# A change to a kernel

A Trainium2 kernel in raw Bass. Each change is traced through the code before it is run; then its result is given, and at the end why.

## The inputs

The reference program's inputs, by name, type and shape:

~~~text
x: float32 [8, 112, 256]
ctx_1024: float32 [8, 375, 256]
mask_Bx1xSxS2_bk1: bool [8, 1, 112, 375]
g_xattn: float32 [1]
g_ffn: float32 [1]
L0_xattn_Wq: float32 [256, 256]
L0_xattn_bq: float32 [256]
L0_xattn_Wk: float32 [256, 256]
L0_xattn_bk: float32 [256]
L0_xattn_Wv: float32 [256, 256]
L0_xattn_bv: float32 [256]
L0_xattn_Wo: float32 [256, 256]
L0_xattn_bo: float32 [256]
L0_ffn_W1: float32 [256, 64]
L0_ffn_b1: float32 [64]
L0_ffn_W2: float32 [64, 8]
L0_ffn_b2: float32 [8]
L0_ffn_Wa: float32 [8, 256, 1024]
L0_ffn_Wb: float32 [8, 1024, 256]
~~~

## The kernel

This version passes the check below. Parts that the changes do not touch are left out, as marked.

~~~python
from contextlib import ExitStack
import concourse.bass as bass
from concourse import mybir
F32 = mybir.dt.float32
F16 = mybir.dt.float16
BF16 = mybir.dt.bfloat16
U8 = mybir.dt.uint8
U32 = mybir.dt.uint32
ALU = mybir.AluOpType
ACT = mybir.ActivationFunctionType
AX = mybir.AxisListType
B, SQ, D, SK = 8, 112, 256, 375
NH, HD = 16, 16
DT = D // 128
KC = 3
CK = SK // KC
PAIRS = NH // 2
COUPLES = PAIRS // 2
HP = PAIRS // 2
QUAD = 4 * SQ
KROW = PAIRS * SK + 8
FF, NZ, RH, TOPK = 1024, 8, 64, 3
# ... lines 23 to 28 stand in the diff
PARTS = 8
NPART = NZ * PARTS
RING = 6
PRING = 5
ROUTES = ((0, B - 3), (B - 3, 3))
VC = HD + 1
ST_BANKS = (2, 3)
O_BANK = 5
MISC_BANKS, TAIL_BANKS = (4, 6, 7), (6, 7)
def parts_at(b, slot):
    at = 0
    for i in range(-1, B):
        for j in range(4):
# ... lines 42 to 44 left out
            at += n
    return range(0)
def there(b):
    return 0 <= b < B
# ... lines 49 to 58 stand in the diff
TAIL = (("X2T", B - 2), ("OT", B - 1), ("ON", B - 1), ("OP", B - 1), ("X2T", B - 1), ("H", 1), ("L", 1), ("W", 1))
FREED = {
    "V0": lambda i: ("v_done", 2 * i + 1), "V1": lambda i: ("v_done", 2 * i + 2), "XT": lambda i: ("xt_done", i + 1),
    "X2T": lambda i: ("pooled_done", i + 1), "BO": lambda i: ("bo_ready", 1), "MX0": lambda i: ("ms_done", 2 * i + 1),
# ... lines 63 to 68 left out
class Spare:
# ... lines 70 to 79 left out
        self.at = {name: i for i, name in enumerate(names)}
        self.names, self.banks = names, banks
    def bank(self, name):
        return self.banks[self.at[name]]
    def full(self, name):
        return self.at[name] + 1
# ... lines 86 to 95 left out
class Steps:
    def __init__(self, eng, sem):
        self.eng, self.sem, self.n = eng, sem, 0
    def link(self, ins):
        ins.then_inc(self.sem, 1)
        self.n += 1
        self.eng.wait_ge(self.sem, self.n)
def need(eng, sem, n):
    if n > 0:
        eng.wait_ge(sem, n)
def flamingo_layer(nc, x, ctx, mask, g_xattn, g_ffn, Wq, bq, Wk, bk, Wv, bv, Wo, bo,
                   W1, b1, W2, b2, Wa, Wb, out):
    with ExitStack() as stack:
        def sb(name, shape, dt=F32):
            return stack.enter_context(nc.sbuf_tensor(name, shape, dt))
        def sem(name):
# ... lines 112 to 117 stand in the diff
        wb = sb("wb", [128, NZ * 2 * FT * D], F16)
        stage = sb("stage", [128, RING, PART])
        wqkvo = sb("wqkvo", [128, 4, DT, D])
# ... lines 121 to 127 left out
        b2_r = sb("b2_r", [B, NZ])
        gates = sb("gates", [128, 2])
# ... lines 130 to 151 stand in the diff
        xr = sb("xr", [SQ, 2, D])
        x2 = sb("x2", [SQ, D])
        rows = sb("rows", [SQ, D])
# ... lines 155 to 166 left out
        nmr2 = sb("nmr2", [SQ, 1])
        pooled = sb("pooled", [128, DT, B])
# ... lines 169 to 189 stand in the diff
        wst3 = wqkvo[:, 0:3, :, :].rearrange("p n t d -> p (n t d)").bitcast(F16)
        wst1 = qbd[:, 0, :, :, :].rearrange("p e j f -> p (e j f)")[:, 0:CHUNK]
        ob = [kst_flat[0:SQ, 2 * FF + 2 * D * i:2 * FF + 2 * D * (i + 1)].bitcast(F32) for i in range(2)]
        rb = [xa[:], kst_flat[0:SQ, 2 * FF + 4 * D:2 * FF + 6 * D].bitcast(F32)]
        hT = stage[:].rearrange("p a f -> p (a f)")[:, 0:2 * FT * SQ].bitcast(F16).rearrange("p (a f) -> p a f", a=2)
# ... lines 195 to 204 stand in the diff
                 "wst_done g1_done gelu_done hthi_done htlo_done g2_done y_done r_loaded0 r_loaded1 x2b_loaded0 x2b_loaded1 out_written0 out_written1").split()
# ... lines 206 to 211 stand in the diff
        out_written = [s["out_written0"], s["out_written1"]]
        part_loaded = [s["part_loaded%d" % i] for i in range(RING // 2)]
        def tile(b, g, c):
            return (b * COUPLES + g) * KC + c
# ... lines 216 to 219 left out
        def spare_bank(name):
            return bank[:, spare.bank(name), :]
        def part_dst(k, hl):
            z, q = k // PARTS, k % PARTS
            t = wa if q < 4 else wb
            at = z * (4 * CHUNK) + hl * (2 * CHUNK) + (q % 4) * PART
            return t[:, at:at + PART]
        def full(eng, name):
            eng.wait_ge(s["misc_full"], spare.full(name))
        block = stack.enter_context(nc.Block())
        @block.sync
        def _(sp):
# ... lines 232 to 252 left out
            def write_k(b, t):
                if there(b):
                    sp.wait_ge(s["klo_done"], b * 2 + t + 1)
                    sp.dma_start(k_scr[b, t, :, :, :, :].rearrange("i a j f -> j i a f"),
                                 k_hl[:, t, :, :]).then_inc(k_written[t], 16)
            def read_q(b, h):
                if there(b):
                    sp.wait_ge(s["q_written"], b * 64 + 64)
                    need(sp, s["pe_st"], tile(b - 2, 2 * h + 2, 0))
                    need(sp, s["dve_max"], s1_no(b - 2, 4 * h + 4, 0))
                    run = PAIRS * SQ
                    for e in range(2):
                        sp.dma_start(qbd[64 * e:64 * e + 64, b % 2, e, HP * h:HP * h + HP, :].rearrange("p j f -> p (j f)"),
                                     bass.AP(q_scr.tensor, (b * DT + e) * (HD * 2 * run) + HP * h * SQ,
                                             [[run, 2 * HD], [0, 2], [1, HP * SQ]])).then_inc(kq_in[b % 2][h], 16)
            def read_k(b, h):
                if there(b):
                    need(sp, s["pe_st"], tile(b - 2, 2 * h + 2, 0))
                    need(sp, s["dve_max"], s1_no(b - 2, 4 * h + 4, 0))
                    for e in range(2):
                        sp.wait_ge(k_written[e], b * 16 + 16)
                        for i in range(2):
# ... lines 275 to 280 stand in the diff
                    sp.dma_start(xr[:, b % 2, :], x[b, :, :]).then_inc(xr_loaded[b % 2], 16)
            def store_r(b):
                if there(b):
                    sp.wait_ge(s["res_done"], b + 1)
                    sp.dma_start(r_scr[b, :, :], xr[:, b % 2, :]).then_inc(s["r_written"], 16)
            def store_x2(b):
                if there(b):
                    sp.wait_ge(s["x2lo_done"], b + 1)
                    sp.dma_start(x2_scr[b, :, :], x2T[:].rearrange("p a f -> p (a f)")).then_inc(s["x2_written"], 16)
            def load_r(b):
                sp.wait_ge(s["r_written"], b * 16 + 16)
                sp.dma_start(rb[b % 2], r_scr[b, :, :]).then_inc(r_loaded[b % 2], 16)
            def load_x2(b):
                sp.wait_ge(s["x2_written"], b * 16 + 16)
                sp.dma_start(x2b[:, b % 2, :], x2_scr[b, :, :]).then_inc(x2b_loaded[b % 2], 16)
            def store_index(g):
                sp.wait_ge(s["idx_done"], g + 1)
                b0, n = ROUTES[g]
                sp.dma_start(idx_row[:, b0 * TOPK:(b0 + n) * TOPK], pidx[g][0:n, 0:TOPK]).then_inc(s["idx_loaded"], 16)
            def store_out(b):
                sp.wait_ge(s["y_done"], b + 1)
                sp.dma_start(out[b, :, :], ob[b % 2]).then_inc(out_written[b % 2], 16)
            load_x(0)
            load_ctx(0)
# ... lines 305 to 321 stand in the diff
                    load_r(0)
# ... lines 323 to 330 stand in the diff
            load_r(1)
            store_x2(B - 2)
# ... lines 333 to 344 left out
            for i in range(2):
                sp.wait_ge(out_written[i], 16 * (B // 2))
        @block.gpsimd
        def _(pool):
            g = nc.gpsimd
            chain = Steps(pool, s["pool_chain"])
# ... lines 351 to 362 left out
            def scale_part(k):
                st = stage[:, k % RING, :]
# ... lines 365 to 369 left out
            def norm(ve_, nm_, rstd_, nmr_, ready, n, signal):
                pool.wait_ge(ready, n)
                chain.link(g.tensor_tensor(rstd_[:, :], ve_[:, :], half[0:SQ, :], ALU.pow))
                g.tensor_tensor(nmr_[:, :], nm_[:, :], rstd_[:, :], ALU.mult).then_inc(signal, 1)
# ... lines 374 to 379 left out
            def add_bo(b):
                if there(b):
                    pool.wait_ge(s["bo_ready"], 1)
                    pool.wait_ge(xr_loaded[b % 2], 16 * (b // 2) + 16)
                    g.tensor_tensor(xr[:, b % 2, :], xr[:, b % 2, :], bo_r[0:SQ, :], ALU.add).then_inc(s["xr_ready"], 1)
            chain.link(g.memset(half[:, :], -0.5))
            chain.link(g.memset(ident[:, :], 0.0))
            g.affine_select(out=ident[:, :], in_=ident[:, :], compare_op=ALU.not_equal, fill=1.0,
                            base=0, pattern=[[-1, 128]], channel_multiplier=1).then_inc(s["ident_ready"], 1)
            norm1(0)
# ... lines 390 to 405 stand in the diff
            g.dma_start(b1_c[:, :], b1.rearrange("(p o) -> p o", o=1), allow_slow_non_contiguous=True).then_inc(s["const_loaded"], 16)
            g.dma_start(b2_r[:, :], bass.AP(b2.tensor, 0, [[0, B], [1, NZ]])).then_inc(s["const_loaded"], 16)
            for b in range(-2, B):
                for slot in range(4):
# ... lines 410 to 426 left out
        def _(act):
# ... lines 428 to 430 left out
            a.dma_start(bk_c[:, :], bk.rearrange("(t p) -> p t", p=128), allow_slow_non_contiguous=True).then_inc(s["bk_loaded"], 16)
            a.dma_start(bq_c[:, :], bq.rearrange("(t p) -> p t", p=128), allow_slow_non_contiguous=True).then_inc(s["bq_loaded"], 16)
            a.dma_start(bv_c[:, :], bv.rearrange("(t p) -> p t", p=128), allow_slow_non_contiguous=True).then_inc(s["bv_loaded"], 16)
            a.dma_start(gates[:, 0:1], bass.AP(g_xattn.tensor, 0, [[0, 128], [1, 1]])).then_inc(s["g_loaded"], 16)
            a.dma_start(gates[:, 1:2], bass.AP(g_ffn.tensor, 0, [[0, 128], [1, 1]])).then_inc(s["g_loaded"], 16)
            a.dma_start(wqkvo[:, 3, :, :], view_w(Wo)).then_inc(s["wo_loaded"], 16)
            def exp_tile(b, g, c):
                if there(b):
# ... lines 439 to 445 stand in the diff
                    if b > 0:
                        full(act, ("OT", b - 1))
                    a.activation(o_sb[:, :], bank[:, O_BANK, 0:QUAD], ACT.Copy).then_inc(s["act_o"], 1)
            def xt_copy(b):
                if there(b):
                    name = ("XT", b)
                    full(act, name)
                    a.activation(tT[:, :], spare_bank(name)[:, 0:DT * SQ], ACT.Copy).then_inc(s["xt_done"], 1)
            def ot_copy(b):
                if there(b):
                    name = ("ON", b)
                    full(act, name)
                    a.activation(tT[:, :], spare_bank(name)[:, 0:DT * SQ], ACT.Copy).then_inc(s["ot_done"], 1)
            def x2_hi(b):
                if there(b):
                    name = ("X2T", b)
                    full(act, name)
                    need(act, s["x2_written"], b * 16)
                    a.activation(x2T[:, 0, :], spare_bank(name)[:, 0:DT * SQ], ACT.Copy).then_inc(s["x2hi_done"], 1)
            def mask_bias(b):
                if there(b):
# ... lines 467 to 473 stand in the diff
                    a.activation(xa[:, :], xa[:, :], ACT.Identity, bias=nmr[:, :], scale=rstd[:, :]).then_inc(s["xn_done"], 1)
            def normed2(b):
                if there(b):
                    act.wait_ge(s["ln2_rstd"], b + 1)
                    need(act, s["res_done"], b)
                    if b > 0:
                        full(act, ("X2T", b - 1))
                    a.activation(x2[:, :], xr[:, b % 2, :], ACT.Identity, bias=nmr2[:, :], scale=rstd2[:, :]).then_inc(s["x2_done"], 1)
            def v_copy(b, half_):
# ... lines 483 to 492 stand in the diff
                act.wait_ge(s["gates_ready"], 1)
                act.wait_ge(s["wo_loaded"], 16)
                wo = wqkvo[:, 3, :, :].rearrange("p t n -> p (t n)")
                a.activation(wo, wo, ACT.Copy, scale=tgate[:, 0:1]).then_inc(s["wo_scaled"], 1)
            def max_copy(b, h):
# ... lines 498 to 511 stand in the diff
                    full(act, name)
                    need(act, s["q_written"], b * 64)
                    for t in range(DT):
                        a.activation(q_hl[:, t, 0, :], spare_bank(name)[:, t * SQ:(t + 1) * SQ], ACT.Identity,
                                     bias=bq_c[:, t:t + 1]).then_inc(s["qhi_done"], 1)
            def k_hi(b, t):
                if there(b):
# ... lines 519 to 521 left out
                    a.activation(k_hl[:, t, 0, :], spare_bank(name)[:, 0:SK], ACT.Identity, bias=bk_c[:, t:t + 1]).then_inc(s["khi_done"], 1)
            def w_hi(k):
                if 0 <= k < NPART:
                    act.wait_ge(s["scaled"], k + 1)
                    a.activation(part_dst(k, 0), stage[:, k % RING, :], ACT.Copy).then_inc(s["hi_done"], 1)
            def route_hidden(g):
# ... lines 528 to 530 left out
                a.activation(h_s[:, 0:n], spare_bank(("H", g))[0:RH, 0:n], ACT.Tanh, bias=b1_c[:, :], scale=1.0 / SQ).then_inc(s["h_act"], 1)
            def route_exp(g):
                n = ROUTES[g][1]
                act.wait_ge(s["nmx_done"], g + 1)
                a.activation(ez[0:n, :], lg[0:n, :], ACT.Exp, bias=nmx[0:n, :], accum_out=zs[0:n, :]).then_inc(s["e_done"], 1)
# ... lines 536 to 538 left out
            a.activation(wq, wq, ACT.Copy, scale=HD ** -0.5).then_inc(s["wq_scaled"], 1)
            for b in range(-2, B):
                n, m, o = b + 1, b + 2, b - 1
                exp_tile(b, 0, 0)
# ... lines 543 to 554 stand in the diff
                exp_tile(b, 1, 0)
                exp_tile(b, 1, 1)
                exp_tile(b, 1, 2)
                if b == -2:
                    act.wait_ge(s["bq_loaded"], 16)
# ... lines 560 to 568 stand in the diff
                    route_exp(0)
                exp_tile(b, 2, 0)
# ... lines 571 to 583 stand in the diff
                if b == -2:
                    tanh_gates()
                if b == B - 2:
                    route_hidden(0)
            def hidden(u):
                act.wait_ge(s["wbc_done"], 1 if u // TOPK < ROUTES[1][0] else 2)
                need(act, s["g2_done"], u - 1)
                for hf in range(2):
# ... lines 592 to 594 left out
                    a.activation(h_w[:, cols], bank[:, 2 * (u % 2) + hf, 0:QUAD], ACT.Gelu_apprx_tanh, scale=1.0 / WSCALE).then_inc(s["gelu_done"], 1)
                    act.wait_ge(s["gelu_done"], 2 * u + hf + 1)
                    a.activation(hT[:, u % 2, cols], h_w[:, cols], ACT.Copy, scale=wbc[:, u:u + 1]).then_inc(s["hthi_done"], 1)
# ... lines 598 to 617 left out
        def _(dve):
            v = nc.vector
            st = Steps(dve, s["dve_step"])
            def row_max(b, p):
# ... lines 622 to 640 stand in the diff
                st.link(v.bn_aggr(mv_[:, :], stat_[:, :]))
                st.link(v.tensor_scalar(nm_[:, :], mv_[:, 0:1], -1.0, None, ALU.mult))
                v.tensor_scalar(ve_[:, :], mv_[:, 1:2], EPS, None, ALU.add).then_inc(ready, 1)
            def ln1_stats(b):
                if there(b):
                    dve.wait_ge(s["x_loaded"], b * 16 + 16)
                    layernorm_stats(xa[:, :], stat, mv, ve, nm, s["ln1_var"])
            def cx_copy(b):
# ... lines 649 to 655 stand in the diff
                    v.scalar_tensor_tensor(out=k_hl[:, t, 1, :], in0=spare_bank(("K%d" % t, b))[:, 0:SK], scalar=bk_c[:, t:t + 1],
                                           in1=k_hl[:, t, 0, :], op0=ALU.add, op1=ALU.subtract).then_inc(s["klo_done"], 1)
            def q_lo(b):
                if there(b):
                    name = ("Q", b)
                    dve.wait_ge(s["qhi_done"], 2 * b + 2)
                    for t in range(DT):
                        ins = v.scalar_tensor_tensor(out=q_hl[:, t, 1, :], in0=spare_bank(name)[:, t * SQ:(t + 1) * SQ], scalar=bq_c[:, t:t + 1],
                                                     in1=q_hl[:, t, 0, :], op0=ALU.add, op1=ALU.subtract)
                    ins.then_inc(s["qlo_done"], 1)
            def o_rows(b):
                if there(b):
                    name = ("OT", b)
                    full(dve, name)
                    src = spare_bank(name)[0:SQ, :].rearrange("q (g j i) -> q g j i", j=4, i=32)
# ... lines 671 to 677 stand in the diff
                    name = ("OP", b)
                    full(dve, name)
                    dve.wait_ge(s["xr_ready"], b + 1)
                    v.tensor_tensor(xr[:, b % 2, :], spare_bank(name)[0:SQ, 0:D], xr[:, b % 2, :], ALU.add).then_inc(s["yo_done"], 1)
                    dve.wait_ge(s["yo_done"], b + 1)
                    layernorm_stats(xr[:, b % 2, :], stat2, mv2, ve2, nm2, s["ln2_var"])
            def result(b):
                if there(b):
                    dve.wait_ge(s["x2_done"], b + 1)
                    v.scalar_tensor_tensor(out=xr[:, b % 2, :], in0=x2[:, :], scalar=tgate[0:SQ, 1:2], in1=xr[:, b % 2, :], op0=ALU.mult,
                                           op1=ALU.add).then_inc(s["res_done"], 1)
            def x2_lo(b):
                if there(b):
                    dve.wait_ge(s["x2hi_done"], b + 1)
                    src = spare_bank(("X2T", b))[:, 0:DT * SQ]
                    v.tensor_tensor(x2T[:, 1, :], src, x2T[:, 0, :], ALU.subtract).then_inc(s["x2lo_done"], 1)
                    v.tensor_reduce(pooled[:, :, b:b + 1], src.rearrange("p (t f) -> p t f", t=DT), AX.X,
                                    ALU.add).then_inc(s["pooled_done"], 1)
            def route_logits(g):
# ... lines 697 to 701 left out
                v.tensor_scalar(nmx[0:n, :], top[0:n, 0:1], -1.0, None, ALU.mult).then_inc(s["nmx_done"], 1)
            def route_top(g):
                n = ROUTES[g][1]
                dve.wait_ge(s["e_done"], g + 1)
                st.link(v.reciprocal(zr[0:n, :], zs[0:n, :]))
                st.link(v.tensor_scalar(pz[0:n, :], ez[0:n, :], zr[0:n, :], None, ALU.mult))
                st.link(v.max(ptop[0:n, :], pz[0:n, :]))
                v.max_index(pidx[g][0:n, :], ptop[0:n, :], pz[0:n, :]).then_inc(s["idx_done"], 1)
                st.link(v.tensor_reduce(ts[0:n, :], ptop[0:n, 0:TOPK], AX.X, ALU.add))
                st.link(v.reciprocal(tr[0:n, :], ts[0:n, :]))
                st.link(v.tensor_scalar(wz[0:n, :], ptop[0:n, 0:TOPK], tr[0:n, :], None, ALU.mult))
                v.tensor_tensor(wdiag[0:n, 0:n, :], bass.AP(wz, 0, [[TOPK, n], [0, n], [1, TOPK]]),
                                bass.AP(ident, 0, [[128, n], [1, n], [0, TOPK]]), ALU.mult).then_inc(s["wdiag_done"], 1)
            def route_shares(g):
                b0, n = ROUTES[g]
                full(dve, ("W", g))
                v.tensor_copy(wbc[:, b0 * TOPK:(b0 + n) * TOPK], spare_bank(("W", g))[:, 0:n * TOPK]).then_inc(s["wbc_done"], 1)
            v.memset(qbd[:].rearrange("p a e j f -> p (a e j f)"), 0.0).then_inc(s["zeroed"], 1)
# ... lines 720 to 754 stand in the diff
                    dve.wait_ge(s["gates_ready"], 1)
                    full(dve, ("BO", 0))
                    v.scalar_tensor_tensor(out=bo_r[0:SQ, :], in0=bo_r[0:SQ, :], scalar=tgate[0:SQ, 0:1], in1=spare_bank(("BO", 0))[0:SQ, 0:D],
                                           op0=ALU.mult, op1=ALU.add).then_inc(s["bo_ready"], 1)
                    v.tensor_scalar(tf_w[:, :], tgate[:, 1:2], 1.0 / WSCALE, None, ALU.mult).then_inc(s["tfw_done"], 1)
                if b == B - 1:
                    dve.wait_ge(s["tfw_done"], 1)
                    route_shares(0)
            def copy_weights(u):
# ... lines 764 to 767 left out
                v.tensor_copy(wst3, wa[:, bass.ds(e * (4 * CHUNK), 3 * CHUNK)]).then_inc(s["wst_done"], 1)
                v.tensor_copy(wst1, wa[:, bass.ds(e * (4 * CHUNK) + 3 * CHUNK, CHUNK)]).then_inc(s["wst_done"], 1)
# ... lines 770 to 786 left out
            dve.wait_ge(s["pe_st"], tile(B - 1, 0, 0))
# ... lines 788 to 813 left out
        def _(pe):
            T = nc.tensor
            wq_s, wk_s, wv_s, wo_s = (wqkvo[:, n, :, :] for n in range(4))
# ... lines 817 to 821 left out
            def use_full(ins):
                ins.then_inc(s["misc_full"], 1)
            def s1(b, p):
                if there(b):
                    if p % HP == 0:
                        pe.wait_ge(kq_in[b % 2][p // HP], 96 * (b // 2 + 1))
                    for e in range(2):
                        need(pe, s["dve_max"], s1_no(b, p, e) - 1)
                        T.matmul(bank[0:SQ, e, 0:SK], qbd[:, b % 2, e, p, :], kst[:, b % 2, p * SK:(p + 1) * SK],
                                 start=True, stop=True).then_inc(s["pe_s1"], 1)
            def st_tile(b, g, c):
                if there(b):
                    t = tile(b, g, c)
# ... lines 835 to 852 stand in the diff
                    pe.wait_ge(s["act_exp"], tile(b, g, 2) + 1)
                    if g == 0:
# ... lines 855 to 864 stand in the diff
                if t == 0:
                    pe.wait_ge(s["ctx_loaded"], b * 32 + 32)
                for c in range(KC):
                    ins = T.transpose(m[:, c * CK:(c + 1) * CK], ctx_s[:, c, t * 128:(t + 1) * 128], ident[0:CK, 0:CK])
                use_full(ins)
            def k_proj(name, b, t):
                pe.wait_ge(s["wk_loaded"], 16)
                pe.wait_ge(s["cx0_done"], b + 1)
# ... lines 873 to 886 stand in the diff
                pe.wait_ge(s["xn_done"], b + 1)
                m = use(name)
                for t in range(DT):
                    ins = T.transpose(m[:, t * SQ:(t + 1) * SQ], xa[:, t * 128:(t + 1) * 128], ident[0:SQ, 0:SQ])
                use_full(ins)
            def q_proj(name, b):
                pe.wait_ge(s["wq_scaled"], 1)
# ... lines 894 to 900 left out
            def bv_out(name, b):
                pe.wait_ge(s["bv_loaded"], 16)
                pe.wait_ge(s["wo_scaled"], 1)
                m = use(name)
                for t in range(DT):
# ... lines 906 to 916 stand in the diff
                m = use(name)
                for g in range(COUPLES):
                    ins = T.transpose(m[0:SQ, g * 128:(g + 1) * 128], o_sb[:, g * SQ:(g + 1) * SQ], ident[:, :])
# ... lines 920 to 926 left out
            def o_proj(name, b):
                pe.wait_ge(s["wo_scaled"], 1)
# ... lines 929 to 958 left out
            def put(name):
# ... lines 960 to 968 left out
                else:
                    {"XT": x_t, "X2T": x2_t, "BO": bv_out, "Q": q_proj, "OT": o_t, "ON": o_back,
                     "OP": o_proj, "H": route_h, "L": route_l, "W": route_w}[kind](name, i)
            pe.wait_ge(s["ident_ready"], 1)
# ... lines 973 to 985 stand in the diff
            pe.wait_ge(s["idx_loaded"], 16)
# ... lines 987 to 993 left out
            def g1(u):
# ... lines 995 to 997 left out
                if u < 2:
                    pe.wait_ge(s["dve_max"] if u == 0 else s["act_exp"], s1_no(B, 0, 0) if u == 0 else tile(B, 0, 0))
# ... lines 1000 to 1061 left out
~~~

## The check

Each version is built for the chip and then run in the instruction-level simulator with its race detector on. The run must end, and the outputs must be finite and agree with the reference within bounds. A version can fail by a data race, a semaphore race, a deadlock, NaN or inf, wrong values, a read of memory that it has not written, or a refusal by the build. The simulator fills memory that was never written with NaN and refuses most reads of bytes that still belong to an earlier tile.

## Change 1, to the kernel above

~~~diff
--- before.py
+++ after.py
@@ -23,6 +23,9 @@
 FT = FF // 128
 EPS = 1e-5
 MASKED = -1e15
+FLOOR = 1e14
+TINY = 2.0 ** -100
+KQ = SQ + 3
 WSCALE = 64.0
 CHUNK = 1024
 PART = 512
@@ -49,10 +52,10 @@
 def slot_uses(b, slot):
     n, m, o = b + 1, b + 2, b - 1
     every = (
-        (("V0", n), ("XT", m), ("V1", n), ("MX1", b), ("CX0", m), ("CX1", m)),
-        (("Q", m), ("OT", o), ("K0", m), ("K1", m), ("X2T", b - 2)),
-        (("ON", o),),
-        (("MX0", n), ("OP", o)),
+        (("V0", n), ("XT", m), ("V1", n), ("CX0", m), ("CX1", m), ("MX1", b)),
+        (("K0", m), ("K1", m), ("Q", m), ("OT", o), ("X2T", b - 2)),
+        (("MX0", n), ("ON", o)),
+        (("OP", o),),
     )
     more = {(B - 2, 3): ("H", 0), (B - 1, 0): ("L", 0), (B - 1, 2): ("W", 0), (-1, 3): ("BO", 0)}.get((b, slot))
     return [u for u in every[slot] if there(u[1])] + ([more] if more else [])
@@ -112,6 +115,7 @@
             return stack.enter_context(nc.semaphore(name))
         k_scr = nc.dram_tensor("k_scr", [B, DT, HD, 2, PAIRS, SK], F16).ap()
         q_scr = nc.dram_tensor("q_scr", [B, DT, 2, HD, PAIRS, SQ], F16).ap()
+        m_scr = nc.dram_tensor("m_scr", [B, 2, 12, 2, SQ], BF16).ap()
         r_scr = nc.dram_tensor("r_scr", [B, SQ, D], F32).ap()
         x2_scr = nc.dram_tensor("x2_scr", [B, 128, 2 * DT * SQ], F16).ap()
         wa = sb("wa", [128, NZ * 2 * DT * FF], F16)
@@ -130,22 +134,22 @@
         tgate = sb("tgate", [128, 2])
         tf_w = sb("tf_w", [128, 1])
         ident = sb("ident", [128, 128])
-        ident_b = sb("ident_b", [SQ, SQ], BF16)
-        pick = sb("pick", [128, 4, 128], BF16)
+        rq = sb("rq", [KQ, 2, QUAD], BF16)
+        vsc = sb("vsc", [CK + 1, 1])
         half = sb("half", [128, 1])
         one = sb("one", [B, 1])
         ctx_s = sb("ctx_s", [CK, KC, D])
-        ctxT = sb("ctxT", [128, DT, SK])
+        ctxT = sb("ctxT", [128, DT, SK + 1])
         k_hl = sb("k_hl", [128, DT, 2, SK], F16)
         q_hl = sb("q_hl", [128, DT, 2, SQ], F16)
         kst = sb("kst", [128, 2, PAIRS * SK], F16)
         qbd = sb("qbd", [128, 2, 2, PAIRS, SQ], F16)
-        vp = sb("vp", [CK, 2, KC, NH, VC])
-        pT = sb("pT", [CK, PRING, QUAD])
+        vp = sb("vp", [CK + 1, 2, KC, NH, VC])
+        pT = sb("pT", [CK + 1, PRING, QUAD])
         mask_s = sb("mask_s", [SQ, SK], U8)
-        maskb = sb("maskb", [SQ, 2, SK], BF16)
-        ms = sb("ms", [128, COUPLES, SQ], BF16)
-        peaks = sb("peaks", [SQ, COUPLES, 5, 4])
+        maskb = sb("maskb", [KQ, 2, SK], BF16)
+        ms = sb("ms", [12, 2, SQ], BF16)
+        peaks = sb("peaks", [SQ, COUPLES, 4, 4])
         o_sb = sb("o_sb", [128, QUAD])
         xa = sb("xa", [SQ, D])
         tT = sb("tT", [128, DT * SQ])
@@ -169,21 +173,18 @@
         h_s = sb("h_s", [RH, B])
         lg = sb("lg", [B, NZ])
         top = sb("top", [B, NZ])
-        nmx = sb("nmx", [B, 1])
+        few = sb("few", [B, 5])
+        nmx, zs, zr, ts, tr = (few[:, i:i + 1] for i in range(5))
         ez = sb("ez", [B, NZ])
-        zs = sb("zs", [B, 1])
-        zr = sb("zr", [B, 1])
         pz = sb("pz", [B, NZ])
         ptop = sb("ptop", [B, NZ])
         pidx = [sb("pidx0", [B, NZ], U32), sb("pidx1", [B, NZ], U32)]
-        ts = sb("ts", [B, 1])
-        tr = sb("tr", [B, 1])
         wz = sb("wz", [B, TOPK])
         wdiag = sb("wdiag", [B, B, TOPK])
         wbc = sb("wbc", [128, B * TOPK])
         idx_row = sb("idx_row", [1, B * TOPK], U32)
-        TOP, MID, LOW, NEG = (0, 3), 1, 2, 4
-        uppers = peaks[:].rearrange("q g i j -> q (g i j)").bitcast(BF16).rearrange("q (g i j o) -> q g i j o", g=COUPLES, i=5, o=2)
+        TOP, MID, LOW, NEG = 0, 1, 2, 3
+        uppers = peaks[:].rearrange("q g i j -> q (g i j)").bitcast(BF16).rearrange("q (g i j o) -> q g i j o", g=COUPLES, i=4, o=2)
         x2b = ctxT[:].rearrange("p a f -> p (a f)")[:, 0:2 * DT * SQ].bitcast(F16).rearrange("p (a f) -> p a f", a=2)
         kst_flat = kst[:].rearrange("p a f -> p (a f)")
         h_w = kst_flat[:, 0:2 * FT * SQ].bitcast(F32)
@@ -195,10 +196,10 @@
         bank = stack.enter_context(nc.psum_tensor("bank", [128, 8, 512], F32))
         spare = Spare()
         names = ("wk_loaded wq_loaded wv_loaded wo_loaded bk_loaded bq_loaded bv_loaded const_loaded g_loaded "
-                 "ident_ready pick_ready zeroed gates_ready wq_scaled wo_scaled bo_ready tfw_done x_loaded ctx_loaded mask_loaded xr_loaded0 xr_loaded1 "
+                 "ident_ready rq_ready ones_ready zeroed gates_ready wq_scaled wo_scaled bo_ready tfw_done x_loaded ctx_loaded mask_loaded xr_loaded0 xr_loaded1 "
                  "k_written0 k_written1 q_written kq_in00 kq_in01 kq_in10 kq_in11 r_written x2_written "
                  "part_loaded0 part_loaded1 part_loaded2 scaled hi_done lo_done "
-                 "pe_s1 pe_st pe_pv misc_full dve_max act_exp act_o parts_done ms_done xr_ready "
+                 "pe_s1 pe_st pe_pv misc_full dve_max act_exp act_o parts_done ms_done m_written rq_in0 rq_in1 xr_ready "
                  "v_done xt_done pooled_done cx0_done cx1_done qhi_done qlo_done khi_done klo_done on_done ot_done yo_done "
                  "mask_ready ln1_var ln1_rstd xn_done ln2_var ln2_rstd x2_done x2hi_done x2lo_done res_done pool_chain dve_step "
                  "h_act lg_done nmx_done e_done idx_done wdiag_done wbc_done idx_loaded "
@@ -206,6 +207,7 @@
         s = {n: sem(n) for n in names}
         k_written = [s["k_written0"], s["k_written1"]]
         kq_in = [[s["kq_in00"], s["kq_in01"]], [s["kq_in10"], s["kq_in11"]]]
+        rq_in = [s["rq_in0"], s["rq_in1"]]
         xr_loaded = [s["xr_loaded0"], s["xr_loaded1"]]
         r_loaded = [s["r_loaded0"], s["r_loaded1"]]
         x2b_loaded = [s["x2b_loaded0"], s["x2b_loaded1"]]
@@ -275,6 +277,16 @@
                             sp.dma_start(kst[64 * e + 32 * i:64 * e + 32 * i + 32, b % 2, HP * h * SK:HP * (h + 1) * SK],
                                          bass.AP(k_scr.tensor, (b * DT + e) * (HD * 2 * PAIRS * SK) + HP * h * SK,
                                                  [[PAIRS * SK, HD * 2], [1, HP * SK]])).then_inc(kq_in[b % 2][h], 16)
+            def write_max(b, h):
+                if there(b):
+                    sp.wait_ge(s["ms_done"], 2 * b + h + 1)
+                    sp.dma_start(m_scr[b, h, :, :, :], ms[:, :, :]).then_inc(s["m_written"], 16)
+            def move_max(b, g):
+                if there(b):
+                    sp.wait_ge(s["m_written"], 16 * (2 * b + g // 2 + 1))
+                    need(sp, s["pe_st"], tile(b, g, 0) - KC)
+                    sp.dma_start(rq[SQ:KQ, g % 2, :].rearrange("c (j q) -> c j q", j=4),
+                                 m_scr[b, g // 2, :, g % 2, :].rearrange("(c j) q -> c j q", j=4)).then_inc(rq_in[g % 2], 16)
             def load_xr(b):
                 if there(b):
                     need(sp, s["r_written"], b * 16 - 16)
@@ -305,17 +317,22 @@
             sp.dma_start(wqkvo[:, 2, :, :], view_w(Wv)).then_inc(s["wv_loaded"], 16)
             for b in range(-2, B):
                 n, m, o = b + 1, b + 2, b - 1
+                move_max(b, 1)
                 read_q(n, 1)
                 read_k(n, 1)
                 load_xr(o)
                 load_mask(m)
                 load_x(m + 1)
+                write_max(b, 1)
                 load_ctx(m + 1)
+                move_max(b, 2)
+                write_k(m, 0)
+                write_k(m, 1)
+                move_max(b, 3)
                 write_q(m)
                 store_r(b - 2)
-                write_k(m, 0)
-                write_k(m, 1)
                 store_x2(b - 2)
+                write_max(n, 0)
                 if b == B - 1:
                     store_index(0)
                     sp.wait_ge(s["xt_done"], B)
@@ -323,8 +340,9 @@
                     sp.wait_ge(s["misc_full"], spare.full(("V1", B - 1)))
                     load_x2(0)
                     load_x2(1)
+                read_k(m, 0)
                 read_q(m, 0)
-                read_k(m, 0)
+                move_max(n, 0)
             load_xr(B - 1)
             store_r(B - 2)
             sp.wait_ge(s["pe_st"], tile(B, 0, 0))
@@ -390,16 +408,16 @@
             for k in range(0, RING, 2):
                 load_parts(k)
             pool.wait_ge(s["ident_ready"], 1)
-            chain.link(g.tensor_copy(ident_b[:, :], ident[0:SQ, 0:SQ]))
+            g.tensor_copy(rq[0:SQ, :, :].rearrange("p i (j f) -> p (i j) f", f=SQ),
+                          bass.AP(ident, 0, [[128, SQ], [0, 8], [1, SQ]])).then_inc(s["rq_ready"], 1)
             chain.link(g.memset(one[:, :], 1.0))
-            chain.link(g.memset(ms[:].rearrange("p a f -> p (a f)"), 0.0))
-            chain.link(g.memset(pick[:].rearrange("p a f -> p (a f)"), 0.0))
-            for c in range(3):
-                ins = g.affine_select(out=pick[:, :, :], in_=pick[:, :, :], compare_op=ALU.not_equal, fill=1.0,
-                                      base=-4 * c, pattern=[[-1, 4], [0, 128]], channel_multiplier=1)
-                if c < 2:
-                    chain.link(ins)
-            ins.then_inc(s["pick_ready"], 1)
+            chain.link(g.memset(vsc[:, :], 1.0))
+            g.affine_select(out=vsc[:, :], in_=vsc[:, :], compare_op=ALU.not_equal, fill=TINY,
+                            base=-CK, pattern=[[0, 1]], channel_multiplier=1).then_inc(s["ones_ready"], 1)
+            pool.wait_ge(s["zeroed"], 5)
+            sums = vp[:, :, KC - 1, :, HD]
+            g.affine_select(out=sums, in_=sums, compare_op=ALU.not_equal, fill=SK * TINY,
+                            base=-CK, pattern=[[0, 2], [0, NH]], channel_multiplier=1).then_inc(s["ones_ready"], 1)
             g.dma_start(bo_r[:, :], bass.AP(bo.tensor, 0, [[0, 128], [1, D]])).then_inc(s["const_loaded"], 16)
             g.dma_start(w1_s[:, :, :], W1.rearrange("(t p) n -> p t n", p=128)).then_inc(s["const_loaded"], 16)
             g.dma_start(w2_s[:, :], W2).then_inc(s["const_loaded"], 16)
@@ -439,7 +457,9 @@
                     t = tile(b, g, c)
                     act.wait_ge(s["pe_st"], t + 1)
                     need(act, s["pe_pv"], (t - PRING) // KC + 1)
-                    a.activation(pT[:, t % PRING, :], bank[0:CK, ST_BANKS[t % len(ST_BANKS)], 0:QUAD], ACT.Exp).then_inc(s["act_exp"], 1)
+                    if t == 0:
+                        act.wait_ge(s["zeroed"], 5)
+                    a.activation(pT[0:CK, t % PRING, :], bank[0:CK, ST_BANKS[t % len(ST_BANKS)], 0:QUAD], ACT.Exp).then_inc(s["act_exp"], 1)
             def o_copy(b):
                 if there(b):
                     act.wait_ge(s["pe_pv"], b * COUPLES + COUPLES)
@@ -467,7 +487,9 @@
                     act.wait_ge(s["mask_loaded"], b * 16 + 16)
                     need(act, s["dve_max"], s1_no(b - 1, 0, 0))
                     need(act, s["pe_st"], tile(b - 1, 0, 0))
-                    a.activation(maskb[:, b % 2, 0:SK], mask_s[:, :], ACT.Copy, scale=MASKED).then_inc(s["mask_ready"], 1)
+                    if b == 0:
+                        act.wait_ge(s["zeroed"], 5)
+                    a.activation(maskb[0:SQ, b % 2, 0:SK], mask_s[:, :], ACT.Copy, scale=MASKED).then_inc(s["mask_ready"], 1)
             def normed(b):
                 if there(b):
                     act.wait_ge(s["ln1_rstd"], b + 1)
@@ -483,10 +505,13 @@
                 if there(b):
                     name = ("V%d" % half_, b)
                     full(act, name)
-                    c, n = ((0, 2), (2, 1))[half_]
+                    c, n, rows_ = ((0, 2, CK), (2, 1, CK + 1))[half_]
                     at = (b % 2) * (KC * NH * VC) + c * (NH * VC)
-                    a.activation(bass.AP(vp, at, [[2 * KC * NH * VC, CK], [VC, n * NH], [1, HD]]),
-                                 spare_bank(name)[0:CK, 0:n * D].rearrange("p (h i) -> p h i", i=HD), ACT.Copy).then_inc(s["v_done"], 1)
+                    if b == 0:
+                        act.wait_ge(s["ones_ready"], 2)
+                    a.activation(bass.AP(vp, at, [[2 * KC * NH * VC, rows_], [VC, n * NH], [1, HD]]),
+                                 spare_bank(name)[0:rows_, 0:n * D].rearrange("p (h i) -> p h i", i=HD), ACT.Copy,
+                                 scale=vsc[0:rows_, :]).then_inc(s["v_done"], 1)
             def tanh_gates():
                 act.wait_ge(s["g_loaded"], 32)
                 a.activation(tgate[:, :], gates[:, :], ACT.Tanh).then_inc(s["gates_ready"], 1)
@@ -498,14 +523,14 @@
                 if there(b):
                     name = ("MX%d" % h, b)
                     full(act, name)
-                    need(act, s["pe_st"], tile(b - 1, 2 * h + 2, 0))
-                    a.activation(ms[0:12, 2 * h:2 * h + 2, :].rearrange("r c q -> r (c q)"),
+                    need(act, s["m_written"], 16 * (2 * b + h))
+                    a.activation(ms[0:12, :, :].rearrange("r c q -> r (c q)"),
                                  spare_bank(name).bitcast(BF16)[0:12, 0:2 * SQ], ACT.Copy).then_inc(s["ms_done"], 1)
             def cx_copy(b):
                 if there(b):
                     name = ("CX0", b)
                     full(act, name)
-                    a.activation(ctxT[:, 0, :], spare_bank(name)[:, 0:SK], ACT.Copy).then_inc(s["cx0_done"], 1)
+                    a.activation(ctxT[:, 0, 0:SK], spare_bank(name)[:, 0:SK], ACT.Copy, accum_out=ctxT[:, 0, SK:SK + 1]).then_inc(s["cx0_done"], 1)
             def q_hi(b):
                 if there(b):
                     name = ("Q", b)
@@ -543,12 +568,11 @@
                 exp_tile(b, 0, 1)
                 o_copy(o)
                 exp_tile(b, 0, 2)
-                mask_bias(n)
                 v_copy(n, 0)
                 xt_copy(m)
                 v_copy(n, 1)
+                cx_copy(m)
                 max_copy(b, 1)
-                cx_copy(m)
                 for k in parts_at(b, 0):
                     w_hi(k)
                 normed2(b - 2)
@@ -560,9 +584,9 @@
                     a.activation(bq_c[:, :], bq_c[:, :], ACT.Copy, scale=HD ** -0.5).then_inc(s["wq_scaled"], 1)
                     act.wait_ge(s["wq_scaled"], 2)
                     act.wait_ge(s["bk_loaded"], 16)
-                q_hi(m)
                 k_hi(m, 0)
                 k_hi(m, 1)
+                q_hi(m)
                 for k in parts_at(b, 1):
                     w_hi(k)
                 if b == B - 1:
@@ -571,13 +595,14 @@
                 exp_tile(b, 2, 1)
                 exp_tile(b, 2, 2)
                 x2_hi(b - 2)
+                max_copy(n, 0)
                 ot_copy(o)
                 for k in parts_at(b, 2):
                     w_hi(k)
                 exp_tile(b, 3, 0)
                 exp_tile(b, 3, 1)
                 exp_tile(b, 3, 2)
-                max_copy(n, 0)
+                mask_bias(m)
                 for k in parts_at(b, 3):
                     w_hi(k)
                 normed(m + 1)
@@ -622,19 +647,21 @@
                 if there(b):
                     if p == 0:
                         dve.wait_ge(s["mask_ready"], b + 1)
+                    if p % HP == 0 and b > 0:
+                        full(dve, ("MX%d" % (p // HP), b - 1))
                     for e in range(2):
                         dve.wait_ge(s["pe_s1"], s1_no(b, p, e) + 1)
-                        v.tensor_tensor_reduce(out=bank[0:SQ, e, 0:SK], in0=bank[0:SQ, e, 0:SK], in1=maskb[:, b % 2, 0:SK],
-                                               scale=-1.0, scalar=3.0e38, op0=ALU.add, op1=ALU.min,
-                                               accum_out=peaks[:, p // 2, TOP[b % 2], p % 2 * 2 + e:p % 2 * 2 + e + 1]).then_inc(s["dve_max"], 1)
+                        v.tensor_tensor_reduce(out=bank[0:SQ, e, 0:SK], in0=bank[0:SQ, e, 0:SK], in1=maskb[0:SQ, b % 2, 0:SK],
+                                               scale=-1.0, scalar=FLOOR, op0=ALU.add, op1=ALU.min,
+                                               accum_out=peaks[:, p // 2, TOP, p % 2 * 2 + e:p % 2 * 2 + e + 1]).then_inc(s["dve_max"], 1)
             def less_upper(to, of, g):
                 st.link(v.tensor_reduce(peaks[:, g:g + 2, NEG, :], uppers[:, g:g + 2, of, :, 1:2], AX.X, ALU.add, negate=True))
-                return v.tensor_reduce(peaks[:, g:g + 2, to, :], bass.AP(peaks, (g * 5 + of) * 4, [[COUPLES * 20, SQ], [20, 2], [1, 4], [(NEG - of) * 4, 2]]),
+                return v.tensor_reduce(peaks[:, g:g + 2, to, :], bass.AP(peaks, (g * 4 + of) * 4, [[COUPLES * 16, SQ], [16, 2], [1, 4], [(NEG - of) * 4, 2]]),
                                        AX.X, ALU.add)
             def split_max(b, h):
                 if there(b):
                     dve.wait_ge(s["dve_max"], s1_no(b, 4 * h + 4, 0))
-                    st.link(less_upper(MID, TOP[b % 2], 2 * h))
+                    st.link(less_upper(MID, TOP, 2 * h))
                     less_upper(LOW, MID, 2 * h).then_inc(s["parts_done"], 1)
             def layernorm_stats(src, stat_, mv_, ve_, nm_, ready):
                 st.link(v.bn_stats(stat_[:, :], src))
@@ -649,7 +676,11 @@
                 if there(b):
                     name = ("CX1", b)
                     full(dve, name)
-                    v.tensor_copy(ctxT[:, 1, :], spare_bank(name)[:, 0:SK]).then_inc(s["cx1_done"], 1)
+                    if b == 0:
+                        dve.wait_ge(s["ident_ready"], 1)
+                    src = spare_bank(name)[:, 0:SK]
+                    v.tensor_tensor_reduce(out=ctxT[:, 1, 0:SK], in0=src, in1=bass.AP(half, 0, [[1, 128], [0, SK]]), scale=-2.0, scalar=0.0, op0=ALU.mult, op1=ALU.add,
+                                           accum_out=ctxT[:, 1, SK:SK + 1]).then_inc(s["cx1_done"], 1)
             def k_lo(b, t):
                 if there(b):
                     dve.wait_ge(s["khi_done"], b * 2 + t + 1)
@@ -671,7 +702,7 @@
                     st.link(v.reciprocal(peaks[:, :, NEG, :].rearrange("q g (j o) -> q g j o", o=1), src[:, :, :, HD:HD + 1]))
                     ins = v.tensor_tensor(bass.AP(rows, 0, [[D, SQ], [2 * HD, COUPLES], [HD, 2], [D // 2, 2], [1, HD]]),
                                           src.rearrange("q g (a e) i -> q g a e i", e=2)[:, :, :, :, 0:HD],
-                                          bass.AP(peaks, NEG * 4, [[COUPLES * 20, SQ], [20, COUPLES], [2, 2], [1, 2], [0, HD]]), ALU.mult)
+                                          bass.AP(peaks, NEG * 4, [[COUPLES * 16, SQ], [16, COUPLES], [2, 2], [1, 2], [0, HD]]), ALU.mult)
                     ins.then_inc(s["on_done"], 1)
             def residual(b):
                 if there(b):
@@ -720,35 +751,36 @@
             v.memset(vp[:].rearrange("p a c h i -> p (a c h i)"), 1.0).then_inc(s["zeroed"], 1)
             v.memset(bank[:, O_BANK, :], 0.0).then_inc(s["zeroed"], 1)
             ln1_stats(0)
-            dve.wait_ge(s["zeroed"], 3)
+            v.memset(maskb[96:KQ, :, :], 1.0).then_inc(s["zeroed"], 1)
+            v.memset(pT[96:CK + 1, :, :], 1.0).then_inc(s["zeroed"], 1)
+            dve.wait_ge(s["zeroed"], 5)
             for b in range(-2, B):
                 n, m, o = b + 1, b + 2, b - 1
-                row_max(b, 6)
-                row_max(b, 7)
-                split_max(b, 1)
+                row_max(n, 0)
+                row_max(n, 1)
                 cx_copy(m)
                 if b == B - 1:
                     route_logits(0)
-                row_max(n, 0)
-                row_max(n, 1)
-                if b == -2:
-                    dve.wait_ge(s["wq_scaled"], 2)
-                q_lo(m)
-                o_rows(o)
-                if b == -2:
-                    dve.wait_ge(s["bk_loaded"], 16)
-                k_lo(m, 0)
-                result(b - 2)
-                k_lo(m, 1)
-                if b == B - 1:
-                    route_top(0)
                 row_max(n, 2)
                 row_max(n, 3)
                 split_max(n, 0)
+                if b == -2:
+                    dve.wait_ge(s["wq_scaled"], 2)
+                    dve.wait_ge(s["bk_loaded"], 16)
+                k_lo(m, 0)
+                k_lo(m, 1)
+                q_lo(m)
+                o_rows(o)
+                result(b - 2)
+                if b == B - 1:
+                    route_top(0)
+                row_max(n, 4)
+                row_max(n, 5)
                 x2_lo(b - 2)
                 ln1_stats(m + 1)
-                row_max(n, 4)
-                row_max(n, 5)
+                row_max(n, 6)
+                row_max(n, 7)
+                split_max(n, 1)
                 residual(o)
                 if b == -1:
                     dve.wait_ge(s["const_loaded"], 80)
@@ -835,18 +867,14 @@
                     need(pe, s["act_exp"], t - len(ST_BANKS) + 1)
                     o = bank[:, ST_BANKS[t % len(ST_BANKS)], 0:QUAD]
                     w = 128 if c < KC - 1 else CK
-                    T.matmul(o[0:w, :].rearrange("k (j q) -> k j q", j=4), maskb[:, b % 2, c * CK:c * CK + w],
-                             bass.AP(ident_b, 0, [[SQ, SQ], [0, 4], [1, SQ]]), start=True, stop=False)
+                    if c == 0:
+                        pe.wait_ge(rq_in[g % 2], 16 * (2 * b + g // 2 + 1))
+                    T.matmul(o[0:w, :], maskb[0:KQ, b % 2, c * CK:c * CK + w], rq[0:KQ, g % 2, :], start=True, stop=False)
                     for i in range(2):
                         p = 2 * g + i
-                        T.matmul(o[0:w, i * 2 * SQ:(i + 1) * 2 * SQ].rearrange("k (e q) -> k e q", e=2),
-                                 kst[:, b % 2, p * SK + c * CK:p * SK + c * CK + w], qbd[:, b % 2, :, p, :],
-                                 start=False, stop=False)
-                    if c == 0:
-                        pe.wait_ge(s["ms_done"], 2 * b + g // 2 + 1)
-                    for j in range(4):
-                        ins = T.matmul(o[0:w, j * SQ:(j + 1) * SQ], pick[:, j, 0:w], ms[:, g, :],
-                                       start=False, stop=(j == 3))
+                        ins = T.matmul(o[0:w, i * 2 * SQ:(i + 1) * 2 * SQ].rearrange("k (e q) -> k e q", e=2),
+                                       kst[:, b % 2, p * SK + c * CK:p * SK + c * CK + w], qbd[:, b % 2, :, p, :],
+                                       start=False, stop=(i == 1))
                     ins.then_inc(s["pe_st"], 1)
             def pv(b, g):
                 if there(b):
@@ -855,10 +883,11 @@
                         pe.wait_ge(s["v_done"], 2 * b + 2)
                         need(pe, s["act_o"], b)
                     for c in range(KC):
+                        k = CK + (c == KC - 1)
                         for j in range(4):
                             h = (j % 2) * PAIRS + 2 * g + j // 2
-                            ins = T.matmul(bank[32 * j:32 * j + VC, O_BANK, g * SQ:(g + 1) * SQ], vp[:, b % 2, c, h, :],
-                                           pT[:, tile(b, g, c) % PRING, j * SQ:(j + 1) * SQ], start=(c == 0), stop=(c == KC - 1))
+                            ins = T.matmul(bank[32 * j:32 * j + VC, O_BANK, g * SQ:(g + 1) * SQ], vp[0:k, b % 2, c, h, :],
+                                           pT[0:k, tile(b, g, c) % PRING, j * SQ:(j + 1) * SQ], start=(c == 0), stop=(c == KC - 1))
                     ins.then_inc(s["pe_pv"], 1)
             def ctx_t(name, b, t):
                 m = use(name)
@@ -873,14 +902,15 @@
                 pe.wait_ge(s["cx1_done"], b + 1)
                 m = use(name)
                 for kt in range(DT):
-                    ins = T.matmul(m[:, 0:SK], wk_s[:, kt, t * 128:(t + 1) * 128], ctxT[:, kt, :], start=(kt == 0), stop=(kt == DT - 1))
+                    ins = T.matmul(m[:, 0:SK], wk_s[:, kt, t * 128:(t + 1) * 128], ctxT[:, kt, 0:SK], start=(kt == 0), stop=(kt == DT - 1))
                 use_full(ins)
             def v_proj(name, b, half_):
                 pe.wait_ge(s["wv_loaded"], 16)
                 m = use(name)
                 for c in ((0, 1), (2,))[half_]:
+                    k = CK + (c == KC - 1)
                     for kt in range(DT):
-                        ins = T.matmul(m[0:CK, (c % 2) * D:(c % 2 + 1) * D], ctxT[:, kt, c * CK:(c + 1) * CK], wv_s[:, kt, :],
+                        ins = T.matmul(m[0:k, (c % 2) * D:(c % 2 + 1) * D], ctxT[:, kt, c * CK:c * CK + k], wv_s[:, kt, :],
                                        start=(kt == 0), stop=(kt == DT - 1))
                 use_full(ins)
             def x_t(name, b):
@@ -906,11 +936,11 @@
                     ins = T.matmul(m[0:SQ, 0:D], bass.AP(bv_c, t, [[DT, 128], [0, SQ]]), wo_s[:, t, :], start=(t == 0), stop=(t == DT - 1))
                 use_full(ins)
             def max_t(name, b, h):
-                pe.wait_ge(s["pick_ready"], 1)
+                pe.wait_ge(s["rq_ready"], 1)
                 pe.wait_ge(s["parts_done"], 2 * b + h + 1)
                 m = use(name).bitcast(BF16)
                 for i in range(2):
-                    ins = T.transpose(m[0:12, i * SQ:(i + 1) * SQ], uppers[:, 2 * h + i, b % 2:b % 2 + 3, :, 1].rearrange("q c j -> q (c j)"), ident_b[:, :])
+                    ins = T.transpose(m[0:12, i * SQ:(i + 1) * SQ], uppers[:, 2 * h + i, 0:3, :, 1].rearrange("q c j -> q (c j)"), rq[0:SQ, 0, 0:SQ])
                 use_full(ins)
             def o_t(name, b):
                 pe.wait_ge(s["act_o"], b + 1)
@@ -973,13 +1003,12 @@
             pe.wait_ge(s["zeroed"], 3)
             for b in range(-2, B):
                 for slot in range(4):
-                    n, p = (b, 6) if slot == 0 else (b + 1, 2 * slot - 2)
                     st_tile(b, slot, 0)
-                    s1(n, p)
+                    s1(b + 1, 2 * slot)
                     st_tile(b, slot, 1)
                     pv(b if slot else b - 1, (slot - 1) % COUPLES)
                     st_tile(b, slot, 2)
-                    s1(n, p + 1)
+                    s1(b + 1, 2 * slot + 1)
                     for name in slot_uses(b, slot):
                         put(name)
             pv(B - 1, COUPLES - 1)
~~~

### Trace

1. Hunks in order.
- Constants `FLOOR`, `TINY`, `KQ` = 115. `slot_uses` reorders the spare-bank uses: MX1 after CX1, K0/K1 before Q, MX0 into slot 2, OP alone in slot 3.
- DRAM `m_scr`; `rq` [115,2,448] and `vsc` replace `ident_b` and `pick`. `ctxT` gains a column; `vp` and `pT` gain a row; `maskb` gains 3 rows; `ms` and `peaks` shrink.
- `few` packs five columns; `TOP` becomes one slot.
- Semaphores `rq_ready`, `ones_ready`, `m_written`, `rq_in0/1`.
- SP: `write_max`, `move_max`, new loop order. Pool: `rq` identity, `vsc`, `sums`.
- ACT: 125-row exp, scaled `v_copy`, accumulating `cx_copy`, new order. DVE: `row_max` waits, summing `cx_copy`, two memsets, new order.
- PE: one mask-plus-max matmul, 126-row PV and V1, `max_t` from `rq`, s1 shifted by one slot.

2. Space. Out: 224 + 1024 + 896 + 320 and five small columns. In: 1792 + 448 + 256, `vsc`, 8 bytes of `ctxT`, 20 of `few`. Unpadded, that is 2528 against 2484, growth of 44 bytes; with 32-byte slots it shrinks by 64. Large visible tensors already approach the limit, and the total cannot be formed because declarations are left out. Growth is negligible either way.

3. Does the new matmul compute the same score? `maskb[0:KQ, ...]` against `rq[0:KQ, g % 2, :]`: rows 0–111 are the mask times four identities, giving maskb[q,k]. Rows 112–114 are ones times the three negated-max parts. `uppers[..., 0:3, :, 1]` transposes to row c*4+j, and `move_max` splits `(c j)` onto partition 112+c, column j*112+q. Column j = i*2+e matches `p % 2 * 2 + e`. The first matmul starts all 448 columns, so the zero region is cleared once and the kst matmuls add. Values agree.

4. Fully masked row: the minimum starts at `FLOOR` = 1e14, so scores are -1e15 + 1e14 and every exp is 0. Is 0/0 reached? `pT` row 125 is 1 and `sums` puts 375·2^-100 in the denominator. V1's row 125 projects `ctxT[:, kt, 375]`, the context sum, scaled by `TINY`. The quotient is mean V, with reciprocal near 3.4e27, finite. Ordinary rows gain about 3e-28 in the denominator.

5. Who writes those added bytes? `memset(maskb[96:KQ])` and `memset(pT[96:CK+1])` start at partition 96 and bring `zeroed` to 5. ACT waits `zeroed` 5 before mask_bias(0) and tile 0. PE waits only 3; can it read row 112 early? `st_tile` waits `rq_in`, which descends through m_written, ms_done, MX and `parts_done` from DVE, itself past `dve.wait_ge(s["zeroed"], 5)`. Ordered. `vp` sums: Pool waits `zeroed` 5, and v_copy at b = 0 waits `ones_ready` 2. `vsc` memset is chained before its select.

6. Context sums: ACT writes `ctxT[:, 0, 375]` by accum_out, and DVE writes index 1 from src·(-0.5)·(-2), init 0. `row_max` uses the same scale-then-reduce form. `half` has row length 1, so `[[1,128],[0,SK]]` steps one partition; `ident_ready` follows its write. V1 reads columns 250..375, inside 376. The PSUM input is single, so the operand rule holds. CX0(m) follows V1(n) on PE, and MATMULs complete in program order, so overwriting `ctxT` after `full` is safe.

7. Single `TOP`: can row_max(b) overwrite values MX(b-1) still reads? `if p % HP == 0 and b > 0: full(dve, ("MX%d" ...` waits MX0 for groups 0–1 and MX1 for groups 2–3. MID, LOW follow on DVE. AP strides 64, 16 and (3-of)*4 fit the four-slot layout. o_rows rewrites only NEG, which `max_t` does not read.

8. Move chain. max_copy k waits m_written 16k; write k waits ms_done k+1. Writes therefore never overlap, and 16(2b+h+1) means that one landed. `move_max(b,g)` waits pe_st ≥ tile(b,g,0)-3 = tile(b,g-1,0), so tiles of g-2, the same `rq` half, are done. At (0,0) and (0,1) the need is ≤ 0; at (7,3) it is 90, covering tile(7,1,2). `rq_in[g%2]` reaches 16(2b+g//2+1), one move outstanding per half. The Trainium skill says only the full 16 proves landing, and these waits are full.

9. Does SP, being in order, close a cycle? b = -2: no max work; load, CX, K, Q, then read_k(0,0). b = -1: s1(0,0..7), with read_q/read_k(0,1) before slot 2; split_max(0,0) after s1(0,3), MX0 in slot 2, write_max(0,0), move_max(0,0). Middle b: move(b,1) needs only batch b-1 tiles. write_max(b,1) needs MX1(b), whose parts came from split_max(n,1) of the previous iteration, and whose V1 bank needs v_copy(n,1), placed ahead on ACT. move(b,2) precedes write_k. k_lo follows slot 1's s1, so move(b,3) is issued once slot 1 finishes, before PE needs it in slot 3. write_max(n,0) needs MX0(n) in slot 2, fed by move(b,2). At b = 7 the n and m calls vanish and moves 1–3 still come first.

10. Queue orders against the bank ring of three. ACT: V0, XT, V1, CX0, MX1 matches PE; K0, K1, Q matches; x2_hi, max_copy(n,0), ot_copy matches X2T, MX0, ON. DVE: CX1, then row_max 2–3, split, K, Q, OT. MX0 reuses Q's bank after q_lo, ahead on DVE. OP reuses X2T's bank; x2_lo follows row_max 5, which slot 2 feeds. The cycle question ends without one, as far as printed. Spare's body and most of FREED are left out.

11. Reuse after shifts. mask_bias(m) moves to the end of iteration b, waiting s1_no(n,0,0) and tile(n,0,0), both finished with batch b = m-2, the same parity. read_q(n,1) waits tile(n-2,4,0), so half 1 of batch b-1 is read. read_k(m,0) waits tile(b,2,0). `x2b` still fits in 752 columns; load_x2 follows V1(7).

12. Pool's new wait `zeroed` 5: DVE reaches it through ln1_stats(0), which needs only the x load. No loop back to Pool. The Pool copy into `rq` touches partitions 0–111; DMAs touch 112–114.

13. Weighing: no certain fault was met. The riskiest access is the DMA into `rq[SQ:KQ, g % 2]`, closed by `need(sp, s["pe_st"], tile(b, g, 0) - KC)` and the `rq_in` wait. Remaining doubt lies in left-out Pool and Spare lines and the tight space. The forecast is a pass.

Verdict before the run: it passes the check (chance of passing: 82 in 100).

### Result

The version failed with a data race.

~~~text
RaceCondition: Single-core race (core 0)
WRITE(peaks) without proper synchronization with prior op READ(peaks) which is DVE instruction #434, but this WRITE is only synchronized with DVE instructions through #433.
Prior Instruction I-2728 : DVE TensorReduce wait:S[dve_step]>=89 out=[dt.float32@peaks_set+8:[[64, 112], [16, 2], [1, 4]]] in=[dt.float32@peaks_set+4:[[64, 112], [16, 2], [1, 4], [8, 2]]] op=AluOpType.add axis=AxisListType.X  update:S[parts_done]++1
Current Instruction I-2730 : DVE Reciprocal wait:S[misc_full]>=99 out=[dt.float32@peaks_set+12:[[64, 112], [16, 4], [1, 4]]] in=[dt.float32@bank_set+3600:[[4096, 112], [32, 16]]]  update:S[dve_step]++1
~~~

## Trying a fix

The prior TensorReduce is the LOW reduce of `split_max(n, 0)`: from `peaks+4` with inner step 8 it reads MID and NEG. The current Reciprocal in `o_rows` writes NEG at `peaks+12`; DVE progress is proved only through #433, the linked MID reduce. The new DVE order puts `split_max(n, 0)` ahead of `o_rows(o)`. With `m` present, OT likely reuses K0's bank, freed by a later DVE instruction. At b = B - 2, `k_lo` and `q_lo` vanish, so `misc_full` 99 proves nothing about #434. A repair must make the last NEG read complete before a later NEG write. Waiting for its own `parts_done` count inside `split_max` covers both halves and every successor; a wait in `o_rows` would need a clamped count. Later NEG overwrites by `split_max` after `on_done` are ordered through `pe_s1` and `dve_max`.

~~~diff
--- before.py
+++ after.py
@@ -664,4 +664,5 @@
                     st.link(less_upper(MID, TOP, 2 * h))
                     less_upper(LOW, MID, 2 * h).then_inc(s["parts_done"], 1)
+                    dve.wait_ge(s["parts_done"], 2 * b + h + 1)
             def layernorm_stats(src, stat_, mv_, ve_, nm_, ready):
                 st.link(v.bn_stats(stat_[:, :], src))
~~~

`split_max` runs in the order (0,0), (0,1), (1,0) and so on, so the counts 1 to 16 match `2 * b + h + 1`. The wait depends only on the DVE instruction just issued, so it adds no cycle, and it orders NEG's last read before the Reciprocal. No space is added. The remaining risk is a second fault in the last two iterations or the left-out expert phase, which the first run had not reached; the printed reuse there looks ordered. Chance of passing: 85 in 100.

The patched version passed the check.

The pass confirms that one wait after each `split_max` orders the pair; the patched version was not run on a chip. It cures the fault and keeps the reorder, but makes DVE wait for LOW 16 times, also where another semaphore already orders the pair. `o_rows` could hold the wait. "#433, the linked MID reduce" is false: LOW's predecessor is the second `less_upper`'s linked NEG reduce. K0's bank reuse is a guess at left-out lines. The link from `misc_full` 99 to b = B - 2 rests on them too: if `Spare` counts the uses in the order of `slot_uses`, trips -2 to 5 hold 95 uses and slot 0 of b = 6 holds V0, V1 and MX1, so OT(5) is use 99.

## Why change 1 failed

The rule comes from the message: the check asks that a write be ordered by a wait or an explicit drain after an earlier read of the same bytes, even on one DVE queue. Formerly `split_max(b, 1)` came before `o_rows(o)`, and MX1(b), which waits `parts_done`, came before OT on PE. Now MX0 follows OT. The run does not show whether a chip would give a wrong value here: the Trainium skill's VectorE page measures stale values for a read after a write with no semaphore, and this pair is a write after a read.

The trace in hindsight. Step 7 went wrong. It closed `o_rows` with "o_rows rewrites only NEG, which `max_t` does not read", naming one reader of `peaks`. It passed over a reader of NEG in `split_max`, the second `tensor_reduce` in `less_upper`, through `[(NEG - of) * 4, 2]`.

Step 10 listed DVE's new order, "row_max 2–3, split, K, Q, OT", and compared it only with bank reuse. It treated the middle trips as typical; the printed `there(b)` guards and `slot_uses` show what is missing at b = 6, where m = 8. The space sum in step 2 and the `pe_st` count of 90 in step 8 recount correctly.

To carry over. When a reorder swaps two operations on one engine that share a scratch column, check which semaphore orders the earlier read before the later write, and repeat the check on the last trips, where guarded operations between them disappear.
